# A change to a kernel

A Trainium2 kernel in Tile. Each change is traced through the code before it is run; then its result is given, and at the end why.

## The inputs

From the reference program:

~~~python
kernel_name = 'mk_seq_preln_d4_jaxref_r8_30f0a4'
~~~

The reference program's inputs, by name, type and shape:

~~~text
L0_attn_x: float32 [16, 256, 128]
L0_attn_gamma: float32 [128]
L0_attn_w_q: float32 [128, 1024]
L0_attn_w_kv: float32 [128, 2048]
L0_attn_null_kv: float32 [16, 4, 64]
L0_attn_q_scale: float32 [64]
L0_attn_k_scale: float32 [64]
L0_attn_w_out: float32 [1024, 128]
L0_ffn_w1: float32 [128, 512]
L0_ffn_b1: float32 [512]
L0_ffn_w2: float32 [512, 128]
L0_ffn_b2: float32 [128]
L1_attn_Wc_down: float32 [128, 64]
L1_attn_Wq_up: float32 [64, 128]
L1_attn_Wkv_up: float32 [64, 16]
L1_attn_Wc_proj: float32 [128, 128]
L1_ffn_w1_w: float32 [512, 128]
L1_ffn_w1_s: float32 [512]
L1_ffn_w2_w: float32 [512, 128]
L1_ffn_w2_s: float32 [512]
L1_ffn_h1_w: float32 [512, 512]
L1_ffn_h1_s: float32 [512]
L1_ffn_h2_w: float32 [512, 512]
L1_ffn_h2_s: float32 [512]
L1_ffn_w3_w: float32 [128, 512]
L1_ffn_w3_s: float32 [128]
L2_attn_W_qkv: float32 [128, 3072]
L2_attn_b_qkv: float32 [3072]
L2_attn_W_out: float32 [1024, 128]
L2_attn_b_out: float32 [128]
L2_ffn_gate_w: float32 [8, 128]
L2_ffn_gate_b: float32 [8]
L2_ffn_w1: float32 [8, 512, 128]
L2_ffn_b1: float32 [8, 512]
L2_ffn_w2: float32 [8, 128, 512]
L2_ffn_b2: float32 [8, 128]
L3_attn_w_in: float32 [384, 128]
L3_attn_b_in: float32 [384]
L3_attn_w_out: float32 [128, 128]
L3_attn_b_out: float32 [128]
L3_ffn_W_r: float32 [128, 128]
L3_ffn_W_k: float32 [128, 128]
L3_ffn_W_v: float32 [128, 128]
L3_ffn_mu_r: float32 [128]
L3_ffn_mu_k: float32 [128]
~~~

## The kernel

This version passes the check below. Parts that the changes do not touch are left out, as marked.

~~~python
import math
from contextlib import ExitStack
import concourse.bass as bass
import concourse.tile as tile
from concourse import mybir
from concourse.masks import make_identity
from concourse._compat import with_exitstack
F32 = mybir.dt.float32
U32 = mybir.dt.uint32
AF = mybir.ActivationFunctionType
ALU = mybir.AluOpType
AX = mybir.AxisListType
P = 128
B, T, D = 16, 256, 128
NH = 16
# ... lines 16 to 33 left out
def _offsets(spec):
    at, o = {}, 0
    for name, n in spec:
        at[name] = (o, o + n)
# ... lines 38 to 40 left out
def preln_d4_kernel(ctx: ExitStack, tc: tile.TileContext, x_in, vecs, rows, bv2, nullk, nullv,
                    wa0, wlat, wb1, wa2, wb2, gatew, moeb2, wa3, out):
    nc = tc.nc
    PSUM = bass.MemoryType.PSUM
    cp = ctx.enter_context(tc.tile_pool(name="const", bufs=1))
    xp = ctx.enter_context(tc.tile_pool(name="x", bufs=1))
    wp = ctx.enter_context(tc.tile_pool(name="weights", bufs=1))
    lnp = ctx.enter_context(tc.tile_pool(name="ln", bufs=2))
    pss = ctx.enter_context(tc.tile_pool(name="ps_s", bufs=4, space=PSUM))
    pst = ctx.enter_context(tc.tile_pool(name="ps_t", bufs=3, space=PSUM))
    pso = ctx.enter_context(tc.tile_pool(name="ps_o", bufs=1, space=PSUM))
    def bank(pool, tag):
        return pool.tile([P, 512], F32, tag=tag, name=tag)
# ... lines 54 to 62 left out
    def load(spec, src, tag, parts=P, by=1):
        at, n = _offsets(spec)
        t = wp.tile([parts, n], F32, tag=tag, name=f"w_{tag}")
        for a, z in at.values():
            step = max(1024, (z - a) // by)
# ... lines 68 to 94 left out
    ident = cp.tile([P, P], F32, tag="ident", name="ident")
# ... lines 96 to 107 left out
    def causal(tag, window):
        m = cp.tile([P, 384], F32, tag=tag, name=tag)
        nc.gpsimd.memset(m, 0.0)
        nc.gpsimd.affine_select(out=m[:, 0:128], in_=m[:, 0:128], compare_op=ALU.is_ge, fill=NEG,
                                base=0, pattern=[[-1, 128]], channel_multiplier=1)
        nc.gpsimd.affine_select(out=m[:, 128:384], in_=m[:, 128:384], compare_op=ALU.is_ge, fill=NEG,
                                base=128, pattern=[[-1, 256]], channel_multiplier=1)
        if window:
# ... lines 116 to 130 stand in the diff
            dve(n)
# ... lines 132 to 156 stand in the diff
            nc.tensor.transpose(ps[:, i * P:(i + 1) * P], xn[:, i, :], ident)
        return ps
    def mm(o, lhsT, rhs, start=True, stop=True, **kw):
        nc.tensor.matmul(o, lhsT, rhs, start=start, stop=stop, **kw)
    def x_of(b):
        return xg[b // 2][:, (b % 2) * 2:(b % 2) * 2 + 2, :]
    def tok_major_add(b, y):
        nc.vector.tensor_tensor(x_of(b), y[:, 0:256].rearrange("p (c d) -> p c d", d=D), x_of(b), ALU.add)
        dve(256)
    def to_xnT(pool, xn, nt, gamma=None):
        ps = transposed(xn, nt)
        xnT = pool.tile([P, nt * P], F32, tag="xnT", name="xnT")
        if gamma is not None:
            act(xnT, ps[:, 0:nt * P], AF.Copy, nt * P, scale=gamma)
# ... lines 171 to 245 stand in the diff
        o_ps = bank(pso, "o")
        for pair in range(2):
            for k, (kc, q0, at) in enumerate(blocks):
                for j in range(2):
                    hj = 2 * pair + j
                    h = 4 * u + hj
                    mm(o_ps[j * 64:j * 64 + 64, pair * 256 + q0:pair * 256 + 256], V[:, kc, h * 64:(h + 1) * 64],
                       pT[:, hj, at:at + 256 - q0], k == 0 and pair == 0, k == len(blocks) - 1,
                       skip_group_check=True)
        evac(OT[:, 2 * u:2 * u + 2, :], o_ps.rearrange("p (c q) -> p c q", c=2))
    def wide_out(b, tiles, w_out, more=None):
        y = bank(pst, "t")
        OT = tiles["OT"]
        for qc in range(2):
            for c in range(8):
                mm(y[:, qc * P:(qc + 1) * P], OT[:, c, qc * P:(qc + 1) * P], w_out[:, c * D:(c + 1) * D],
                   c == 0, c == 7 and more is None)
            if more is not None:
                more(y, qc)
        tok_major_add(b, y)
    def narrow_keys(pool, KT):
        KM = pool.tile([P, 4, 256], F32, tag="KM", name="KM")
# ... lines 268 to 275 stand in the diff
            r = slice(32 * g, 32 * g + 32)
            if u == 0:
# ... lines 278 to 308 stand in the diff
        qc = 0 if u == 0 else 1
        for k in range(4):
            hh, kc = (k, 0) if u == 0 else (2 * u - 2 + k // 2, k % 2)
            a = (256 if hh == 3 else 0) + qc * P
            for g in range(4):
                mm(o_ps[32 * g:32 * g + 32, a:a + P], st["V"](kc, g, hh), pT[:, k, g * P:(g + 1) * P],
                   u == 0 and k == 0, u == 2 and k == 3, skip_group_check=True)
        if u == 2:
            oT = pool.tile([P, 512], F32, tag="oT", name="oT")
            evac(oT, o_ps)
            st["oT"] = oT
    def narrow_out1(pool, b, st):
        t = bank(pst, "t")
        for i in range(4):
            nc.tensor.transpose(t[:, i * P:(i + 1) * P], st["oT"][:, i * P:(i + 1) * P], ident)
        t5 = t.rearrange("p (s q g r) -> p s q g r", s=2, q=2, g=4)
        rs = pool.tile([P, 2, 4, 4], F32, tag="rsum", name="rsum")
        o_sb = pool.tile([P, 2, 4, 4, 8], F32, tag="o_sb", name="o_sb")
        for q in range(2):
            nc.vector.reciprocal(rs[:, q, :, 0:3], t5[:, 0, q, :, 24:27])
            nc.vector.reciprocal(rs[:, q, :, 3:4], t5[:, 1, q, :, 24:25])
            nc.vector.tensor_tensor(o_sb[:, q, :, 0:3, :],
                                    t5[:, 0, q, :, 0:24].rearrange("p g (h d) -> p g h d", d=8),
                                    rs[:, q, :, 0:3].unsqueeze(3).broadcast_to([P, 4, 3, 8]), ALU.mult)
            nc.vector.tensor_tensor(o_sb[:, q, :, 3, :], t5[:, 1, q, :, 0:8],
                                    rs[:, q, :, 3:4].broadcast_to([P, 4, 8]), ALU.mult)
            dve(460)
        st["o_sb"] = o_sb
    def narrow_out2(pool, b, st):
        t = bank(pst, "t")
        for qc in range(2):
            nc.tensor.transpose(t[:, qc * P:(qc + 1) * P],
                                st["o_sb"][:, qc].rearrange("p g h d -> p (g h d)"), ident)
        st["yT"] = pool.tile([P, 256], F32, tag="yT", name="yT")
        evac(st["yT"], t[:, 0:256], 256)
    def narrow_out3(b, st, w_out):
        y = bank(pst, "t")
        for qc in range(2):
            mm(y[:, qc * P:(qc + 1) * P], st["yT"][:, qc * P:(qc + 1) * P], w_out)
        tok_major_add(b, y)
    with tc.tile_pool(name="a0c", bufs=1) as ac, tc.tile_pool(name="a0", bufs=2) as ap:
        wqkv = w0[:, w0_at["qkv"][0]:w0_at["qkv"][1]]
# ... lines 351 to 356 left out
        bias = ac.tile([P, NH, 258], F32, tag="bias", name="bias")
# ... lines 358 to 360 left out
        kqs = ac.tile([P, 1], F32, tag="kqs", name="kqs")
        nc.vector.scalar_tensor_tensor(kqs, vec("qs"), 8.0, vec("ks"), ALU.mult, ALU.mult)
        nsq = ac.tile([16, 2, 64], F32, tag="nsq", name="nsq")
        nc.vector.tensor_tensor(nsq, nk_raw, nk_raw, ALU.mult)
        nss = ac.tile([16, 2], F32, tag="nss", name="nss")
        nc.vector.tensor_reduce(nss, nsq, AX.X, ALU.add)
        nc.vector.tensor_scalar(nss, nss, 1e-24, None, ALU.max)
        rsqrt(nss, 2)
        nkn = ac.tile([16, 2, 64], F32, tag="nkn", name="nkn")
        nc.vector.tensor_tensor(nkn, nk_raw, nss.unsqueeze(2).broadcast_to([16, 2, 64]), ALU.mult)
        nk_ps = bank(pst, "t")
        nc.tensor.transpose(nk_ps[:, 0:16], nkn.rearrange("p j d -> p (j d)"), ident[0:16, 0:16])
        nkT = ac.tile([P, 8, 2], F32, tag="nkT", name="nkT")
        nc.vector.tensor_scalar(nkT.rearrange("p c n -> p (c n)"), nk_ps[:, 0:16], kqs, None, ALU.mult)
        nv_ps = bank(pst, "t")
        for c in range(8):
            mm(nv_ps[0:32, 0:D], nv_sb[:, c, :], wout[:, c * D:(c + 1) * D], c == 0, c == 7)
# ... lines 378 to 386 stand in the diff
            V = ap.tile([P, 2, 1024], F32, tag="V", name="V")
            pn = ap.tile([P, 2, 16, 2], F32, tag="pn", name="pn")
# ... lines 389 to 462 stand in the diff
                nc.tensor.transpose(t[0:32, qc * P:(qc + 1) * P],
                                    st["pn"][:, qc].rearrange("p h n -> p (h n)"), ident)
            st["pnT"] = ap.tile([32, 256], F32, tag="pnT", name="pnT")
            evac(st["pnT"], t[0:32, 0:256], 256)
# ... lines 467 to 473 stand in the diff
            x = xg[g]
            xnT = to_xnT(fp, layernorm(x, 4), 4)
            nc.gpsimd.tensor_tensor(x, x, row_over("f0b2", 4), ALU.add)
            hT = fp.tile([P, 4, 512], F32, tag="hT", name="hT")
            for c in range(4):
                ps = bank(pss, "s")
                mm(ps, w0[:, o1 + c * P:o1 + (c + 1) * P], xnT)
                nc.scalar.activation(hT[:, c, :], ps, AF.Gelu, bias=vec("f0b1", c))
            y = bank(pst, "t")
            for i in range(4):
                for c in range(4):
                    mm(y[:, i * P:(i + 1) * P], hT[:, c, i * P:(i + 1) * P],
                       w0[:, o2 + c * D:o2 + (c + 1) * D], c == 0, c == 3)
            nc.vector.tensor_tensor(x, y.rearrange("p (c d) -> p c d", d=D), x, ALU.add)
    with tc.tile_pool(name="a1c", bufs=1) as ac, tc.tile_pool(name="a1", bufs=2) as ap:
        mask1 = causal("mask1", False)
        wdown = w0[:, w0_at["down"][0]:w0_at["down"][1]]
        wproj = w0[:, w0_at["proj"][0]:w0_at["proj"][1]]
        lq, lk, lv = wl_at["q"], wl_at["k"], wl_at["v"]
        ones1 = ac.tile([P, 4, 32], F32, tag="ones1", name="ones1")
        nc.gpsimd.memset(ones1, 0.0)
# ... lines 495 to 503 stand in the diff
            mm(ps[0:64, 0:256], wdown, xnT)
            lat = ap.tile([64, 256], F32, tag="lat", name="lat")
            evac(lat, ps[0:64, 0:256], 256)
            yield
            QT = ap.tile([P, 256], F32, tag="QT", name="QT")
            KT = ap.tile([P, 256], F32, tag="KT", name="KT")
            ps = bank(pst, "t")
            mm(ps[:, 0:256], wl[:, lq[0]:lq[1]], lat)
            mm(ps[:, 256:512], wl[:, lk[0]:lk[1]], lat)
            act(QT, ps[:, 0:256], AF.Copy, 256, scale=1.0 / math.sqrt(8.0))
            evac(KT, ps[:, 256:512], 256)
            st.update(QT=QT, KM=narrow_keys(ap, KT))
            yield
            V = ap.tile([P, 2, 4, 32], F32, tag="V", name="V")
            ps = bank(pst, "t")
            for i in range(2):
                mm(ps[:, i * P:(i + 1) * P], lat[:, i * P:(i + 1) * P], wl[:, lv[0]:lv[1]])
            nc.vector.tensor_tensor(V, ps[:, 0:256].rearrange("p (c h d) -> p c h d", c=2, h=4),
                                    ones1.unsqueeze(1).broadcast_to([P, 2, 4, 32]), ALU.add)
# ... lines 523 to 538 stand in the diff
        for g in range(8):
            x = xg[g]
            xnT = to_xnT(fp, layernorm(x, 4), 4)
            hT = fp.tile([P, 4, 512], F32, tag="hT", name="hT")
            for c in range(4):
                pa = bank(pss, "s")
                mm(pa, w1[:, at["w1"] + c * P:at["w1"] + (c + 1) * P], xnT)
                pb = bank(pss, "s")
                mm(pb, w1[:, at["w2"] + c * P:at["w2"] + (c + 1) * P], xnT)
                sl = fp.tile([P, 512], F32, tag="silu", name="silu")
                nc.scalar.activation(sl, pa, AF.Silu, scale=vec("f1s1", c))
                nc.vector.scalar_tensor_tensor(hT[:, c, :], pb, vec("f1s2", c), sl, ALU.mult, ALU.mult)
            for name, s in (("h1", "f1h1"), ("h2", "f1h2")):
                nT = fp.tile([P, 4, 512], F32, tag=name, name=name)
                for o in range(4):
                    ps = bank(pss, "s")
                    for c in range(4):
                        a = at[name] + c * 512 + o * P
                        mm(ps, w1[:, a:a + P], hT[:, c, :], c == 0, c == 3)
                    nc.scalar.activation(nT[:, o, :], ps, AF.Gelu, scale=vec(s, o))
                hT = nT
            y = bank(pst, "t")
            for i in range(4):
                for c in range(4):
                    a = at["w3"] + c * D
                    mm(y[:, i * P:(i + 1) * P], hT[:, c, i * P:(i + 1) * P], w1[:, a:a + D],
                       c == 0, c == 3)
            ys = fp.tile([P, 4, D], F32, tag="ys", name="ys")
            nc.vector.tensor_tensor(ys, y.rearrange("p (c d) -> p c d", d=D), row_over("f1s3", 4), ALU.mult)
            nc.gpsimd.tensor_tensor(x, x, ys, ALU.add)
    w3, w3_at = load(WB2, wb2, "wB")
    with tc.tile_pool(name="a2c", bufs=1) as ac, tc.tile_pool(name="a2", bufs=2) as ap:
        bv = ac.tile([P, 1024], F32, tag="bv", name="bv")
        nc.scalar.dma_start(out=bv, in_=bv2.broadcast_to([P, 1024]))
# ... lines 573 to 582 stand in the diff
            V = ap.tile([P, 2, 1024], F32, tag="V", name="V")
            st.update(QT=QT, KT=KT, V=V)
            yield
            for c in range(8):
                ps = bank(pst, "t")
                mm(ps[:, 0:256], wqkv[:, c * P:(c + 1) * P], xnT)
                mm(ps[:, 256:512], wqkv[:, 1024 + c * P:1024 + (c + 1) * P], xnT)
                nc.vector.tensor_scalar(QT[:, c, :], ps[:, 0:256], vec("a2bq", c), 0.125, ALU.add, ALU.mult)
                dve(320)
                act(KT[:, c, :], ps[:, 256:512], AF.Identity, 256, bias=vec("a2bk", c))
                yield
            for i in range(2):
                for c in range(2):
                    ps = bank(pst, "t")
                    mm(ps, xnT[:, i * P:(i + 1) * P], wqkv[:, 2048 + c * 512:2048 + (c + 1) * 512])
                    nc.vector.tensor_tensor(V[:, i, c * 512:(c + 1) * 512], ps,
                                            bv[:, c * 512:(c + 1) * 512], ALU.add)
# ... lines 600 to 618 stand in the diff
        for g in range(8):
            x = xg[g]
            xnT = to_xnT(fp, layernorm(x, 4), 4)
            lg_ps = bank(pso, "o")
            for i in range(4):
                mm(lg_ps[:, i * 8:(i + 1) * 8], xnT[:, i * P:(i + 1) * P], gw_sb)
            lg = fp.tile([P, 4, 8], F32, tag="lg", name="lg")
            nc.vector.tensor_tensor(lg, lg_ps[:, 0:32].rearrange("p (c e) -> p c e", e=8),
                                    row_over("gb", 4), ALU.add)
# ... lines 628 to 645 left out
            for e in range(8):
# ... lines 647 to 657 left out
                for i in range(4):
                    for c in range(4):
                        a = e2 + (e * 4 + c) * D
                        mm(y[:, i * P:(i + 1) * P], hT[:, c, i * P:(i + 1) * P], w3[:, a:a + D],
                           c == 0, c == 3)
                for i in range(4):
                    nc.vector.scalar_tensor_tensor(x[:, i, :], y[:, i * P:(i + 1) * P], oh[:, i, e:e + 1],
                                                   x[:, i, :], ALU.mult, ALU.add)
    with tc.tile_pool(name="a3c", bufs=1) as ac, tc.tile_pool(name="a3", bufs=2) as ap:
        mask3 = causal("mask3", True)
        at = {k: a for k, (a, _) in w4_at.items()}
        VP = []
        for k in range(2):
            t = ac.tile([P, 2, 4, 4, 32], F32, tag=f"VP{k}", name=f"VP{k}")
            nc.gpsimd.memset(t, 0.0)
            for hh in range(4):
# ... lines 674 to 683 stand in the diff
            KT = ap.tile([P, 256], F32, tag="KT", name="KT")
            ps = bank(pst, "t")
            mm(ps[:, 0:256], w4[:, at["q"]:at["q"] + P], xnT)
            mm(ps[:, 256:512], w4[:, at["k"]:at["k"] + P], xnT)
            nc.vector.tensor_scalar(QT, ps[:, 0:256], vec("a3bq"), 1.0 / math.sqrt(8.0), ALU.add, ALU.mult)
            act(KT, ps[:, 256:512], AF.Identity, 256, bias=vec("a3bk"))
            dve(320)
            st.update(QT=QT, KM=narrow_keys(ap, KT))
            yield
            V = ap.tile([P, 2, D], F32, tag="V", name="V")
            ps = bank(pst, "t")
            for i in range(2):
                mm(ps[:, i * P:(i + 1) * P], xnT[:, i * P:(i + 1) * P], w4[:, at["v"]:at["v"] + D])
            nc.vector.tensor_tensor(V, ps[:, 0:256].rearrange("p (c d) -> p c d", d=D),
                                    row_over("a3bv", 2), ALU.add)
            dve(256)
            vp = VP[b % 2]
            V4 = V.rearrange("p c (g h d) -> p c g h d", g=4, h=4)
            for hh in range(4):
                a = 8 * (hh % 3)
# ... lines 704 to 719 stand in the diff
            ps = transposed(layernorm(x, 4), 4)
            xs = fp.tile([P, 2, 257], F32, tag="xs", name="xs")
            nc.gpsimd.memset(xs[:, :, 0:1], 0.0)
            evac(xs[:, :, 1:257], ps.rearrange("p (b t) -> p b t", b=2))
# ... lines 724 to 728 left out
            nc.vector.scalar_tensor_tensor(xk, df, vec("muk"), prev, ALU.mult, ALU.add)
            nc.vector.scalar_tensor_tensor(xr, df, vec("mur"), prev, ALU.mult, ALU.add)
            k_ps = bank(pss, "s")
            mm(k_ps, w4[:, at["fk"]:at["fk"] + D], xk.rearrange("p b t -> p (b t)"))
# ... lines 733 to 750 left out
def _pack(i):
# ... lines 752 to 754 left out
    def chunks(w):
# ... lines 756 to 801 left out
def kernel(**inputs):
# ... lines 803 to 809 left out
    for name, a in _pack({k: _np.asarray(v) for k, v in inputs.items()}).items():
        arrays[f"in_{name}_dram"] = a
        args.append(nc.dram_tensor(f"in_{name}_dram", a.shape, _mybir.dt.from_np(a.dtype), kind="ExternalInput").ap())
    args.append(nc.dram_tensor("out_0_dram", (B, T, D), F32, kind="ExternalOutput").ap())
# ... lines 814 to 817 left out
~~~

## The check

Each version is built for the chip and then run in the instruction-level simulator with its race detector on. The run must end, and the outputs must be finite and agree with the reference within bounds. A version can fail by a data race, a semaphore race, a deadlock, NaN or inf, wrong values, a read of memory that it has not written, or a refusal by the build. The simulator fills memory that was never written with NaN and refuses most reads of bytes that still belong to an earlier tile. Tile gives a tile its slot at its first write; tiles of one tag take their slots in the order in which the code first writes them, while other ready work may be reordered; a deadlock over slots is found when the kernel is built.

## Change 1, to the kernel above

~~~diff
--- before.py
+++ after.py
@@ -116,15 +116,14 @@
             nc.gpsimd.affine_select(out=m[:, 128:384], in_=m[:, 128:384], compare_op=ALU.is_ge,
                                     fill=NEG, base=0, pattern=[[1, 256]], channel_multiplier=-1)
         return m
-    PE_ORDER = {mybir.EngineType.PE}
     load_ns = {"act": 0.0, "dve": 0.0}
     def act(out_ap, in_ap, func, n, **kw):
-        load_ns["act"] += n / 1.2 + 150 + (93 if "accum_out" in kw else 0)
+        load_ns["act"] += n / 1.2 + 70 + (93 if "accum_out" in kw else 0)
         return nc.scalar.activation(out_ap, in_ap, func, **kw)
     def dve(n):
-        load_ns["dve"] += n / 0.96 + 70
+        load_ns["dve"] += n * 1.04 + 70
     def evac(out_ap, in_ap, n=512):
-        if load_ns["act"] + n / 1.2 <= load_ns["dve"] + n / 0.96:
+        if load_ns["act"] + n / 1.2 <= load_ns["dve"] + n * 1.04:
             load_ns["act"] += n / 1.2 + 60
             nc.scalar.copy(out_ap, in_ap)
         else:
@@ -132,25 +131,30 @@
             nc.vector.tensor_copy(out_ap, in_ap)
     def rsqrt(t, n):
         nc.gpsimd.tensor_tensor(t, t, mhalf[:t.shape[0]].broadcast_to([t.shape[0], n]), ALU.pow)
-    def layernorm(src, nt, times=1):
+    def ln_stats(src, nt, times=1):
         st = lnp.tile([P, 4, 6], F32, tag="ln_st", name="ln_st", bufs=3)
         mv = lnp.tile([P, 4, 2], F32, tag="ln_mv", name="ln_mv", bufs=3)
         rs = lnp.tile([P, 4], F32, tag="ln_rs", name="ln_rs", bufs=3)
-        xn = lnp.tile([P, 4, D], F32, tag="ln_xn", name="ln_xn")
         for i in range(nt):
             nc.vector.bn_stats(st[:, i, :], src[:, i, :])
             nc.vector.bn_aggr(mv[:, i, :], st[:, i, :])
-            dve(280)
+            dve(200)
         if times == 1:
             nc.gpsimd.tensor_scalar(rs[:, 0:nt], mv[:, 0:nt, 1], LN_EPS, 1.0, ALU.add, ALU.mult)
         else:
             nc.gpsimd.tensor_scalar(rs[:, 0:nt], mv[:, 0:nt, 1], 1.0 + LN_EPS, LN_EPS * LN_EPS, ALU.mult, ALU.add)
         rsqrt(rs[:, 0:nt], nt)
+        return mv, rs
+    def ln_apply(src, nt, stats):
+        mv, rs = stats
+        xn = lnp.tile([P, 4, D], F32, tag="ln_xn", name="ln_xn")
         for i in range(nt):
             nc.vector.tensor_scalar(xn[:, i, :], src[:, i, :], mv[:, i, 0:1], rs[:, i:i + 1],
                                     ALU.subtract, ALU.mult)
             dve(180)
         return xn
+    def layernorm(src, nt, times=1):
+        return ln_apply(src, nt, ln_stats(src, nt, times))
     def transposed(xn, nt):
         ps = bank(pst, "t")
         for i in range(nt):
@@ -171,75 +175,87 @@
         else:
             evac(xnT, ps[:, 0:nt * P], nt * P)
         return xnT
-    def run(prep, scores, turns, products, finish, nu, lag, steps):
-        todo, ready, kept = [], {}, {}
+    def run(prep, finish, scores, first, second, late, turn, products, nu, lag=2):
+        state, units, ends = {}, {}, []
         total = B * nu
-        for _ in prep(0, ready.setdefault(0, {})):
+        for _ in prep(0, state.setdefault(0, {})):
             pass
-        with tc.manual_schedule(engines=PE_ORDER):
+        with tc.manual_schedule():
             for n in range(total + lag):
+                b, u = divmod(n, nu)
+                m = n - lag
                 if n < total:
-                    b, u = divmod(n, nu)
-                    if u == 0 and b + 1 < B:
-                        todo += list_steps(prep(b + 1, ready.setdefault(b + 1, {})), steps)
-                    left = nu - u
-                    kept[n] = scores(b, u, ready[b])
-                else:
-                    left = 1
-                share = -(-len(todo) // left) if left else len(todo)
-                m = n - lag
-                if m < 0:
-                    for _ in range(share):
-                        todo.pop(0)()
-                    continue
-                b, u = divmod(m, nu)
-                chunks = turns(b, u, ready[b], kept[m])
-                for k, chunk in enumerate(chunks):
-                    chunk()
-                    want = share * (k + 1) // len(chunks) - share * k // len(chunks)
-                    for _ in range(want):
-                        todo.pop(0)()
-                products(b, u, ready[b], kept.pop(m))
-                if u == nu - 1:
-                    st = ready.pop(b)
-                    todo[:0] = [lambda b=b, st=st, f=f: f(b, st) for f in finish]
-            for f in todo:
+                    if u == 0:
+                        gen, done = prep(b + 1, state.setdefault(b + 1, {})) if b + 1 < B else None, 0
+                    units[n] = scores(b, u, state[b])
+                for k in range(4):
+                    if n < total:
+                        first(units[n], k)
+                    if m >= 0:
+                        turn(units[m], k)
+                    if ends:
+                        ends.pop(0)()
+                    if gen is not None:
+                        want = min(prep.steps, (4 * u + k + 1) * prep.steps // (4 * nu - 1))
+                        while done < want:
+                            next(gen)
+                            done += 1
+                    if n < total:
+                        second(units[n], k)
+                    if late is not None:
+                        late(units.get(n), units.get(n - 1), k)
+                if m >= 0:
+                    mb, mu = divmod(m, nu)
+                    products(units.pop(m))
+                    if mu == nu - 1:
+                        st = state.pop(mb)
+                        ends += [lambda f=f, b=mb, st=st: f(b, st) for f in finish]
+            for f in ends:
                 f()
-    def list_steps(gen, count):
-        return [lambda: next(gen, None) for _ in range(count)]
-    def wide_scores(pool, u, widths, K, softmax):
+    def counted(n):
+        def mark(f):
+            f.steps = n
+            return f
+        return mark
+    def wide_scores(pool, u, widths, st):
         sums = pool.tile([P, 8], F32, tag="sums", name="sums", bufs=4)
         rs = pool.tile([P, 8], F32, tag="rsum", name="rsum", bufs=4)
-        n = widths[-1][1]
-        probs = pool.tile([P, 4, n], F32, tag="probs", name="probs", bufs=2)
+        probs = pool.tile([P, 4, widths[-1][1]], F32, tag="probs", name="probs", bufs=3)
+        banks = []
         for pair in range(2):
             s = [bank(pss, "s"), bank(pss, "s")]
+            banks += s
             for qc, (a, z) in enumerate(widths):
                 for j in range(2):
                     r = slice(j * 64, j * 64 + 64)
                     hp = 2 * u + pair
-                    mm(s[j][:, a:z], K["QT"][r, hp, qc * P:(qc + 1) * P], K["KT"][r, hp, 0:z - a])
-            for j in range(2):
-                softmax(4 * u + 2 * pair + j, s[j], probs[:, 2 * pair + j, :],
-                        sums[:, (2 * pair + j) * 2:(2 * pair + j) * 2 + 2])
+                    mm(s[j][:, a:z], st["QT"][r, hp, qc * P:(qc + 1) * P], st["KT"][r, hp, 0:z - a])
+        return dict(u=u, st=st, s=banks, probs=probs, sums=sums, rs=rs, nm={})
+    def wide_late(widths, after=None):
+        def late(unit, before, k):
+            pair, un = (0, unit) if k == 3 else (1, before) if k == 1 else (0, None)
+            if un is None:
+                return
             c = slice(pair * 4, pair * 4 + 4)
-            nc.vector.reciprocal(rs[:, c], sums[:, c])
+            nc.vector.reciprocal(un["rs"][:, c], un["sums"][:, c])
             dve(4)
             for j in range(2):
+                pr = un["probs"][:, 2 * pair + j, :]
                 for qc, (a, z) in enumerate(widths):
-                    k = (2 * pair + j) * 2 + qc
-                    nc.gpsimd.tensor_scalar(probs[:, 2 * pair + j, a:z], probs[:, 2 * pair + j, a:z],
-                                            rs[:, k:k + 1], 1.0, ALU.mult, ALU.mult)
-        return probs
-    def wide_turns(pool, probs, starts):
-        pT = pool.tile([P, 4, len(starts) * P], F32, tag="pT", name="pT", bufs=1)
-        def turn(hj):
-            t = bank(pst, "t")
-            for i, s in enumerate(starts):
-                nc.tensor.transpose(t[:, i * P:(i + 1) * P], probs[:, hj, s:s + P], ident)
-            evac(pT[:, hj, :], t[:, 0:len(starts) * P], len(starts) * P)
-        return pT, [lambda hj=hj: turn(hj) for hj in range(4)]
-    def wide_products(pool, u, tiles, pT, blocks, bufs):
+                    i = (2 * pair + j) * 2 + qc
+                    nc.gpsimd.tensor_scalar(pr[:, a:z], pr[:, a:z], un["rs"][:, i:i + 1], 1.0, ALU.mult, ALU.mult)
+            if pair == 1 and after is not None:
+                after(un)
+        return late
+    def wide_turn(pool, un, hj, starts):
+        if hj == 0:
+            un["pT"] = pool.tile([P, 4, len(starts) * P], F32, tag="pT", name="pT", bufs=1)
+        t = bank(pst, "t")
+        for i, s in enumerate(starts):
+            nc.tensor.transpose(t[:, i * P:(i + 1) * P], un["probs"][:, hj, s:s + P], ident)
+        evac(un["pT"][:, hj, :], t[:, 0:len(starts) * P], len(starts) * P)
+    def wide_products(pool, un, blocks, bufs):
+        u, tiles, pT = un["u"], un["st"], un["pT"]
         if u == 0:
             tiles["OT"] = pool.tile([P, 8, 256], F32, tag="OT", name="OT", bufs=bufs)
         V, OT = tiles["V"], tiles["OT"]
@@ -268,8 +284,7 @@
         nc.gpsimd.tensor_tensor(KM, KT.unsqueeze(1).broadcast_to([P, 4, 256]),
                                 owner.unsqueeze(2).broadcast_to([P, 4, 256]), ALU.mult)
         return KM
-    def narrow_scores(pool, u, st, mask):
-        probs = pool.tile([P, 4, 512], F32, tag="probs", name="probs", bufs=3)
+    def narrow_scores(pool, u, st):
         QT, KM = st["QT"], st["KM"]
         s = [bank(pss, "s") for _ in range(4)]
         for g in range(4):
@@ -278,31 +293,31 @@
                 mm(s[g], QT[r, 0:128], KM[r, :, 0:128])
             else:
                 mm(s[g], QT[r, 128:256], KM[r, 2 * u - 2:2 * u, :])
-        nh, w = (4, 128) if u == 0 else (2, 256)
-        m = mask[:, 0:128] if u == 0 else mask[:, 128:384]
+        probs = pool.tile([P, 4, 512], F32, tag="probs", name="probs", bufs=3)
+        return dict(u=u, st=st, s=s, probs=probs, nm={})
+    def narrow_first(pool, un, g, mask):
+        nh, w = (4, 128) if un["u"] == 0 else (2, 256)
+        m = mask[:, 0:128] if un["u"] == 0 else mask[:, 128:384]
+        nm = un["nm"][g] = pool.tile([P, 4], F32, tag="nm", name="nm", bufs=12)
+        for j in range(nh):
+            c = slice(j * w, (j + 1) * w)
+            nc.vector.tensor_tensor_reduce(un["probs"][:, g, c], un["s"][g][:, c], m, -1.0, 3.0e38,
+                                           ALU.add, ALU.min, nm[:, j:j + 1])
+            dve(w)
+    def narrow_second(un, g):
+        nh, w = (4, 128) if un["u"] == 0 else (2, 256)
+        for j in range(nh):
+            c = slice(j * w, (j + 1) * w)
+            act(un["probs"][:, g, c], un["probs"][:, g, c], AF.Exp, w + 120, bias=un["nm"][g][:, j:j + 1], scale=-1.0)
+    def narrow_turn(pool, un, k):
+        if k == 0:
+            un["pT"] = pool.tile([P, 4, 512], F32, tag="pT", name="pT", bufs=1)
+        t = bank(pst, "t")
         for g in range(4):
-            mx = pool.tile([P, 4], F32, tag="mx", name="mx", bufs=8)
-            nm = pool.tile([P, 4], F32, tag="nm", name="nm", bufs=8)
-            for j in range(nh):
-                c = slice(j * w, (j + 1) * w)
-                nc.vector.tensor_tensor_reduce(probs[:, g, c], s[g][:, c], m, 1.0, -3.0e38, ALU.add, ALU.max,
-                                               mx[:, j:j + 1])
-                dve(w)
-            nc.vector.tensor_scalar(nm[:, 0:nh], mx[:, 0:nh], -1.0, None, ALU.mult)
-            dve(4)
-            for j in range(nh):
-                c = slice(j * w, (j + 1) * w)
-                act(probs[:, g, c], probs[:, g, c], AF.Exp, w + 40, bias=nm[:, j:j + 1])
-        return probs
-    def narrow_turns(pool, u, probs):
-        pT = pool.tile([P, 4, 512], F32, tag="pT", name="pT", bufs=2)
-        def turn(k):
-            t = bank(pst, "t")
-            for g in range(4):
-                nc.tensor.transpose(t[:, g * P:(g + 1) * P], probs[:, g, k * P:(k + 1) * P], ident)
-            evac(pT[:, k, :], t)
-        return pT, [lambda k=k: turn(k) for k in range(4)]
-    def narrow_products(pool, u, st, pT):
+            nc.tensor.transpose(t[:, g * P:(g + 1) * P], un["probs"][:, g, k * P:(k + 1) * P], ident)
+        evac(un["pT"][:, k, :], t)
+    def narrow_products(pool, un):
+        u, st, pT = un["u"], un["st"], un["pT"]
         if u == 0:
             st["o"] = bank(pso, "o")
         o_ps = st["o"]
@@ -378,9 +393,12 @@
         nv_out = ac.tile([32, D], F32, tag="nv_out", name="nv_out")
         nc.vector.tensor_copy(nv_out, nv_ps[0:32, 0:D])
         parts0 = ((0, 130), (130, 388))
-        steps_of = 22
+        @counted(17)
         def prep(b, st):
-            xn = layernorm(x_of(b), 2, times=2)
+            stats = ln_stats(x_of(b), 2, times=2)
+            yield
+            xn = ln_apply(x_of(b), 2, stats)
+            yield
             xnT = to_xnT(ap, xn, 2, gamma=vec("gamma"))
             QT = ap.tile([P, 8, 256], F32, tag="QT", name="QT")
             KT = ap.tile([P, 8, 258], F32, tag="KT", name="KT")
@@ -389,74 +407,85 @@
             st.update(QT=QT, KT=KT, V=V, pn=pn)
             nc.gpsimd.tensor_copy(KT[:, :, 0:2], nkT)
             ss = ap.tile([P, 4, 16], F32, tag="ss", name="ss")
-            raws = []
-            yield
-            for i in range(2):
-                for which in range(2):
-                    n = 2 * i + which
-                    raw = ap.tile([P, 1024], F32, tag=f"raw{n}", name=f"raw{n}", bufs=1)
-                    raws.append(raw)
-                    for c in range(2):
-                        ps = bank(pst, "t")
-                        mm(ps, xnT[:, i * P:(i + 1) * P],
-                           wqkv[:, (2 * which + c) * 512:(2 * which + c + 1) * 512])
-                        half = raw[:, c * 512:(c + 1) * 512]
-                        evac(half, ps)
-                        sq = ap.tile([P, 512], F32, tag="sq", name="sq", bufs=1)
-                        act(sq, half, AF.Square, 552)
-                        nc.vector.tensor_reduce(ss[:, n, c * 8:(c + 1) * 8],
-                                                sq.rearrange("p (h d) -> p h d", d=64), AX.X, ALU.add)
-                        dve(512)
-                        if c == 1:
-                            nc.vector.tensor_scalar(ss[:, n, :], ss[:, n, :], 1e-24, None, ALU.max)
-                            rsqrt(ss[:, n, :], 16)
-                            raw3 = raw.rearrange("p (h d) -> p h d", d=64)
-                            nc.vector.tensor_tensor(raw3, raw3,
-                                                    ss[:, n, :].unsqueeze(2).broadcast_to([P, 16, 64]), ALU.mult)
-                            dve(1050)
-                        yield
-            for i in range(2):
-                for c in range(2):
-                    ps = bank(pst, "t")
-                    mm(ps, xnT[:, i * P:(i + 1) * P], wqkv[:, 2048 + c * 512:2048 + (c + 1) * 512])
-                    evac(V[:, i, c * 512:(c + 1) * 512], ps)
-                    yield
-            for i in range(2):
-                for which in range(2):
-                    raw = raws[2 * i + which]
-                    for c in range(0, 8, 4):
-                        t = bank(pst, "t")
-                        for k in range(4):
-                            nc.tensor.transpose(t[:, k * P:(k + 1) * P],
-                                                raw[:, (c + k) * P:(c + k + 1) * P], ident)
-                        t3 = t.rearrange("p (c q) -> p c q", c=4)
-                        if which == 0:
-                            evac(QT[:, c:c + 4, i * P:(i + 1) * P], t3)
-                        else:
-                            act(KT[:, c:c + 4, 2 + i * P:2 + (i + 1) * P], t3, AF.Copy, 512, scale=kqs)
-                        yield
+            raws = [ap.tile([P, 1024], F32, tag=f"raw{n}", name=f"raw{n}", bufs=1) for n in range(4)]
+            yield
+            def project(n, c):
+                i, which = divmod(n, 2)
+                ps = bank(pst, "t")
+                mm(ps, xnT[:, i * P:(i + 1) * P], wqkv[:, (2 * which + c) * 512:(2 * which + c + 1) * 512])
+                half = raws[n][:, c * 512:(c + 1) * 512]
+                evac(half, ps)
+                sq = ap.tile([P, 512], F32, tag="sq", name="sq", bufs=2)
+                act(sq, half, AF.Square, 540)
+                return sq
+            def sums(n, c, sq):
+                nc.vector.tensor_reduce(ss[:, n, c * 8:(c + 1) * 8], sq.rearrange("p (h d) -> p h d", d=64),
+                                        AX.X, ALU.add)
+                dve(512)
+                if c == 1:
+                    nc.vector.tensor_scalar(ss[:, n, :], ss[:, n, :], 1e-24, None, ALU.max)
+                    rsqrt(ss[:, n, :], 16)
+            def scaled(n, c):
+                r = raws[n][:, c * 512:(c + 1) * 512].rearrange("p (h d) -> p h d", d=64)
+                nc.vector.tensor_tensor(r, r, ss[:, n, c * 8:(c + 1) * 8].unsqueeze(2).broadcast_to([P, 8, 64]),
+                                        ALU.mult)
+                dve(512)
+            def values(k):
+                i, c = divmod(k, 2)
+                ps = bank(pst, "t")
+                mm(ps, xnT[:, i * P:(i + 1) * P], wqkv[:, 2048 + c * 512:2048 + (c + 1) * 512])
+                evac(V[:, i, c * 512:(c + 1) * 512], ps)
+            def turned(n, c):
+                i, which = divmod(n, 2)
+                t = bank(pst, "t")
+                for k in range(4):
+                    nc.tensor.transpose(t[:, k * P:(k + 1) * P], raws[n][:, (4 * c + k) * P:(4 * c + k + 1) * P], ident)
+                t3 = t.rearrange("p (c q) -> p c q", c=4)
+                if which == 0:
+                    evac(QT[:, 4 * c:4 * c + 4, i * P:(i + 1) * P], t3)
+                else:
+                    act(KT[:, 4 * c:4 * c + 4, 2 + i * P:2 + (i + 1) * P], t3, AF.Copy, 540, scale=kqs)
+            sq = {}
+            order = (
+                "p00", "p01 s00", "p10 s01", "p11 s10", "p20 s11", "p21 s20 m00", "p30 s21 m01 t00",
+                "p31 s30 t01 m10", "s31 m11 v0 t10", "t11 v1 m20", "v2 t20 m21", "t21 v3 m30", "m31 t30", "t31",
+            )
+            for step in order:
+                for what in step.split():
+                    n, c = int(what[1]), int(what[2:] or 0)
+                    if what[0] == "p":
+                        sq[n, c] = project(n, c)
+                    elif what[0] == "s":
+                        sums(n, c, sq[n, c])
+                    elif what[0] == "m":
+                        scaled(n, c)
+                    elif what[0] == "t":
+                        turned(n, c)
+                    else:
+                        values(n)
+                yield
         def scores(b, u, st):
-            def softmax(h, s, pr, sums):
-                mx = ap.tile([P, 2], F32, tag="mx", name="mx", bufs=4)
-                nm = ap.tile([P, 2], F32, tag="nm", name="nm", bufs=4)
-                for qc, (a, z) in enumerate(parts0):
-                    nc.vector.tensor_tensor_reduce(pr[:, a:z], s[:, a:z], bias[:, h, 258 - (z - a):258],
-                                                   1.0, -3.0e38, ALU.add, ALU.max, mx[:, qc:qc + 1])
-                    dve(z - a)
-                nc.vector.tensor_scalar(nm, mx, -1.0, None, ALU.mult)
-                dve(2)
-                for qc, (a, z) in enumerate(parts0):
-                    act(pr[:, a:z], pr[:, a:z], AF.Exp, z - a + 40, bias=nm[:, qc:qc + 1],
-                        accum_out=sums[:, qc:qc + 1])
-            probs = wide_scores(ap, u, parts0, st, softmax)
+            return wide_scores(ap, u, parts0, st)
+        def first(un, k):
+            nm = un["nm"][k] = ap.tile([P, 2], F32, tag="nm", name="nm", bufs=8)
             for qc, (a, z) in enumerate(parts0):
-                nc.gpsimd.tensor_copy(st["pn"][:, qc, 4 * u:4 * u + 4, :], probs[:, :, a:a + 2])
-            return probs
-        def turns(b, u, st, probs):
-            st["pT"], chunks = wide_turns(ap, probs, (2, 132, 260))
-            return chunks
-        def products(b, u, st, probs):
-            wide_products(ap, u, st, st["pT"], ((0, 0, 0), (1, P, 256)), 1)
+                nc.vector.tensor_tensor_reduce(un["probs"][:, k, a:z], un["s"][k][:, a:z],
+                                               bias[:, 4 * un["u"] + k, 258 - (z - a):258],
+                                               -1.0, 3.0e38, ALU.add, ALU.min, nm[:, qc:qc + 1])
+                dve(z - a)
+        def second(un, k):
+            pr = un["probs"][:, k, :]
+            for qc, (a, z) in enumerate(parts0):
+                i = 2 * k + qc
+                act(pr[:, a:z], pr[:, a:z], AF.Exp, z - a + 110, bias=un["nm"][k][:, qc:qc + 1], scale=-1.0,
+                    accum_out=un["sums"][:, i:i + 1])
+        def nulls_kept(un):
+            for qc, (a, z) in enumerate(parts0):
+                nc.gpsimd.tensor_copy(un["st"]["pn"][:, qc, 4 * un["u"]:4 * un["u"] + 4, :], un["probs"][:, :, a:a + 2])
+        def turn(un, k):
+            wide_turn(ap, un, k, (2, 132, 260))
+        def products(un):
+            wide_products(ap, un, ((0, 0, 0), (1, P, 256)), 1)
         def out_nulls(b, st):
             t = bank(pst, "t")
             for qc in range(2):
@@ -467,7 +496,7 @@
         def out_y(b, st):
             wide_out(b, st, wout, lambda y, qc: mm(y[:, qc * P:(qc + 1) * P],
                                                    st["pnT"][:, qc * P:(qc + 1) * P], nv_out, False, True))
-        run(prep, scores, turns, products, (out_nulls, out_y), 4, 1, steps_of)
+        run(prep, (out_nulls, out_y), scores, first, second, wide_late(parts0, nulls_kept), turn, products, 4)
     with tc.tile_pool(name="f0", bufs=2) as fp:
         o1, o2 = w0_at["w1"][0], w0_at["w2"][0]
         for g in range(8):
@@ -495,9 +524,12 @@
         for hh in range(4):
             c = 24 + (hh if hh < 3 else 0)
             nc.gpsimd.memset(ones1[:, hh, c:c + 1], 1.0)
-        steps_of = 4
+        @counted(6)
         def prep(b, st):
-            xn = layernorm(x_of(b), 2)
+            stats = ln_stats(x_of(b), 2)
+            yield
+            xn = ln_apply(x_of(b), 2, stats)
+            yield
             xnT = to_xnT(ap, xn, 2)
             yield
             ps = bank(pst, "t")
@@ -523,16 +555,10 @@
             dve(256)
             st["V"] = lambda kc, g, hh: V[:, kc, hh, :]
             yield
-        def scores(b, u, st):
-            return narrow_scores(ap, u, st, mask1)
-        def turns(b, u, st, probs):
-            st["pT", u], chunks = narrow_turns(ap, u, probs)
-            return chunks
-        def products(b, u, st, probs):
-            narrow_products(ap, u, st, st.pop(("pT", u)))
-        run(prep, scores, turns, products,
-            (lambda b, st: narrow_out1(ap, b, st), lambda b, st: narrow_out2(ap, b, st),
-             lambda b, st: narrow_out3(b, st, wproj)), 3, 1, steps_of)
+        run(prep, (lambda b, st: narrow_out1(ap, b, st), lambda b, st: narrow_out2(ap, b, st),
+                   lambda b, st: narrow_out3(b, st, wproj)),
+            lambda b, u, st: narrow_scores(ap, u, st), lambda un, k: narrow_first(ap, un, k, mask1),
+            narrow_second, None, lambda un, k: narrow_turn(ap, un, k), lambda un: narrow_products(ap, un), 3)
     w2, w2_at = load(WA2, wa2, "wA")
     with tc.tile_pool(name="f1", bufs=2) as fp:
         at = {k: a for k, (a, _) in w1_at.items()}
@@ -573,10 +599,13 @@
         wqkv = w2[:, w2_at["qkv"][0]:w2_at["qkv"][1]]
         wout2 = w2[:, w2_at["out"][0]:w2_at["out"][1]]
         parts2 = ((0, 256), (256, 512))
-        steps_of = 13
+        @counted(15)
         def prep(b, st):
-            xn = layernorm(x_of(b), 2)
+            stats = ln_stats(x_of(b), 2)
+            yield
+            xn = ln_apply(x_of(b), 2, stats)
             nc.gpsimd.tensor_tensor(x_of(b), x_of(b), row_over("a2bo", 2), ALU.add)
+            yield
             xnT = to_xnT(ap, xn, 2)
             QT = ap.tile([P, 8, 256], F32, tag="QT", name="QT")
             KT = ap.tile([P, 8, 256], F32, tag="KT", name="KT")
@@ -600,19 +629,23 @@
                     dve(512)
                     yield
         def scores(b, u, st):
-            def softmax(h, s, pr, sums):
-                nm = ap.tile([P, 2], F32, tag="nm", name="nm", bufs=4)
-                nc.vector.tensor_reduce(nm, s.rearrange("p (q k) -> p q k", q=2), AX.X, ALU.max, negate=True)
+            return wide_scores(ap, u, parts2, st)
+        def first(un, k):
+            for h in ((0, 1), (2,), (3,), ())[k]:
+                nm = un["nm"][h] = ap.tile([P, 2], F32, tag="nm", name="nm", bufs=8)
+                nc.vector.tensor_reduce(nm, un["s"][h].rearrange("p (q k) -> p q k", q=2), AX.X, ALU.max, negate=True)
                 dve(512)
+        def second(un, k):
+            for h in ((0, 1), (2,), (3,), ())[k]:
                 for qc, (a, z) in enumerate(parts2):
-                    act(pr[:, a:z], s[:, a:z], AF.Exp, 256, bias=nm[:, qc:qc + 1], accum_out=sums[:, qc:qc + 1])
-            return wide_scores(ap, u, parts2, st, softmax)
-        def turns(b, u, st, probs):
-            st["pT"], chunks = wide_turns(ap, probs, (0, 256, 128, 384))
-            return chunks
-        def products(b, u, st, probs):
-            wide_products(ap, u, st, st["pT"], ((0, 0, 0), (1, 0, 256)), 2)
-        run(prep, scores, turns, products, (lambda b, st: wide_out(b, st, wout2),), 4, 1, steps_of)
+                    i = 2 * h + qc
+                    act(un["probs"][:, h, a:z], un["s"][h][:, a:z], AF.Exp, 330, bias=un["nm"][h][:, qc:qc + 1],
+                        accum_out=un["sums"][:, i:i + 1])
+        def turn(un, k):
+            wide_turn(ap, un, k, (0, 256, 128, 384))
+        def products(un):
+            wide_products(ap, un, ((0, 0, 0), (1, 0, 256)), 2)
+        run(prep, (lambda b, st: wide_out(b, st, wout2),), scores, first, second, wide_late(parts2), turn, products, 4)
     w4, w4_at = load(WA3, wa3, "wA")
     with tc.tile_pool(name="f2", bufs=2) as fp:
         e1, e2 = w3_at["w1"][0], w3_at["w2"][0]
@@ -674,10 +707,13 @@
                 c = 24 + (hh if hh < 3 else 0)
                 nc.gpsimd.memset(t[:, :, :, hh, c:c + 1], 1.0)
             VP.append(t)
-        steps_of = 3
+        @counted(5)
         def prep(b, st):
-            xn = layernorm(x_of(b), 2)
+            stats = ln_stats(x_of(b), 2)
+            yield
+            xn = ln_apply(x_of(b), 2, stats)
             nc.gpsimd.tensor_tensor(x_of(b), x_of(b), row_over("a3bo", 2), ALU.add)
+            yield
             xnT = to_xnT(ap, xn, 2)
             yield
             QT = ap.tile([P, 256], F32, tag="QT", name="QT")
@@ -704,16 +740,10 @@
                 nc.gpsimd.tensor_copy(vp[:, :, :, hh, a:a + 8], V4[:, :, :, hh, :])
             st["V"] = lambda kc, g, hh: vp[:, kc, g, hh, :]
             yield
-        def scores(b, u, st):
-            return narrow_scores(ap, u, st, mask3)
-        def turns(b, u, st, probs):
-            st["pT", u], chunks = narrow_turns(ap, u, probs)
-            return chunks
-        def products(b, u, st, probs):
-            narrow_products(ap, u, st, st.pop(("pT", u)))
-        run(prep, scores, turns, products,
-            (lambda b, st: narrow_out1(ap, b, st), lambda b, st: narrow_out2(ap, b, st),
-             lambda b, st: narrow_out3(b, st, w4[:, at["out"]:at["out"] + D])), 3, 1, steps_of)
+        run(prep, (lambda b, st: narrow_out1(ap, b, st), lambda b, st: narrow_out2(ap, b, st),
+                   lambda b, st: narrow_out3(b, st, w4[:, at["out"]:at["out"] + D])),
+            lambda b, u, st: narrow_scores(ap, u, st), lambda un, k: narrow_first(ap, un, k, mask3),
+            narrow_second, None, lambda un, k: narrow_turn(ap, un, k), lambda un: narrow_products(ap, un), 3)
     with tc.tile_pool(name="f3", bufs=2) as fp:
         for g in range(8):
             x = xg[g]
~~~

### Trace

1. Hunks in order.
 - Cost constants in `act`, `dve` and `evac`.
 - `layernorm` is split into `ln_stats` and `ln_apply` (tags ln_st, ln_mv, ln_rs with 3 slots, ln_xn with 2).
 - `run` is rewritten: lag 2, `tc.manual_schedule()` with no engine set, and prep generators advanced by `next(gen)`.
 - Wide units: `probs` 2 to 3 slots, normalisation moved to `wide_late`, `wide_turn` per head.
 - Narrow units: `mx` goes, `nm` has 12 slots, `pT` goes from 2 slots to 1, sign-flipped reduce.
 - a0: prep reordered by strings, `sq` 1 to 2 slots. a1, a2 and a3: prep gains two yields.

2. Cost constants. They only steer `evac` between ScalarE and VectorE, both of which may read PSUM by the Trainium skill's PSUM page. This closes.

3. Do the step counts match the yields? `want` reaches `prep.steps` when 4u+k+1 = 4nu-1, which is the last unit at k=2.
 - a0: stats, apply and raws give 3 yields, and `order` has 14 strings: 17 = `counted(17)`.
 - a1: stats, apply, xnT, lat, KM, V = 6.
 - a2: 2+1+8+4 = 15.
 - a3: stats, apply, xnT, KM, V = 5.
 No StopIteration arises and no tail is skipped. Each `next` runs the code before its yield, so all operands of batch b+1 exist before `scores(b+1, 0, ...)`. At b=15 `gen` is None, and it stays so for n ≥ total.

4. `units` lookups. At n=0, `units.get(-1)` is None and `late` returns. `units.pop(m)` takes n-2 at the end of a trip, so n-1 is present at k=1. At n=total, k=1 normalises pair 1 of the last unit; k=3 gets None. `turn` for that unit runs at total+1. The final `for f in ends` runs the last finishes.

5. a0 order. Is any value read before it is made?
 - s00 follows p01, s01 follows p10. `rsqrt` for n=0 is at s01 (string 3), m00 at string 6, m01 then t00 at 7, t01 at 8.
 - n=1: s11 at 5, m10 at 8, m11 then t10 at 9, t11 at 10.
 - n=2: s21 at 7, m20 at 10, t20 then m21 at 11, t21 at 12. t20 reads columns 0:512, which m20 scaled.
 - n=3: s31 at 9, m30 at 12, m31 then t30 at 13, t31 at 14.
 The four `values` calls stand at 9 to 12. Squares are taken before scaling. All operands exist.

6. Slots under an all-engine program order: does a first write come, in code order, before the last access of the slot's former owner?
 - `sq`, 2 slots: p10 is the third tile and needs s00, one string earlier. p11 needs s01, p20 needs s10, p21 needs s11, p30 needs s20, p31 needs s21; each is earlier.
 - `raw`, 1 slot: p00 of the next batch follows t31.
 - `probs`, 3 slots: unit n first writes in trip n; unit n-3 was last read by `turn` in trip n-1.
 - `pT`, 1 slot: `turn` k=0 of trip n follows `products` at the end of trip n-1, narrow and wide alike.
 - `nm` wide, 8 slots: four per unit, two units, each consumed in its own trip. Narrow has 12.
 - `sums` and `rsum`, 4 slots: the last use is in trip n+1.
 - PSUM "s", 4 banks: unit n's matmuls need unit n-1's banks read; a0 and narrow read them in `first`, a2 in `first` and `second` for heads (0,1), 2, 3, all within trip n-1.
 - "t", 3 banks: every user evacuates within its own step.

7. Longer-lived buffers with lag 2.
 - a0 `OT`, 1 slot: batch b first writes at the end of trip 4b+2. Batch b-1's finishes are queued at the end of 4b+1 and run in trip 4b+2 at k=0 (`out_nulls`) and k=1 (`out_y`), before that write.
 - `V`, 2 slots: batch b+2 takes b's slot; b's last `products` is at trip 4b+5. In a0, v0 is `next` number 12, and x·17//15 ≥ 12 first at x=11, trip 4b+6. In a2 it is number 12 at x=12, also 4b+6.
 - a1 `V`: the sixth `next` comes at x=11, trip 3b+5; the last read is in trip 3b+4.
 - a3 `VP[b % 2]`: same counts, and the fifth `next` is also at x=11. The old reads precede the overwrite in code.
 - `KT` in a0: its null columns are rewritten by `next` 3 at trip 4b+4; the last scores of b are at 4b+3.
 - Narrow `o` bank: evacuated at u=2, before the next u=0 products.
 No cycle in the printed order: running the code serially satisfies every slot wait.

8. Sign change. The reduce now takes scale -1.0, start 3.0e38, `ALU.add`, `ALU.min`. If the scaled sum is both stored and reduced, probs = -(s+m) and nm = -max. Then Exp with `scale=-1.0` and bias nm gives exp(s+m-max), since the Trainium skill's ScalarE page has func(scale·in+bias). A masked entry becomes large positive, loses the minimum and gives exp of a large negative, 0. Both uses, a0 and narrow, flip consistently. a2 keeps `negate=True` and no scale.

9. `wide_late`. k=3 follows `second` for k=3, so heads 0 and 1 have sums; k=1 of the next trip serves heads 2 and 3. Columns 0:4 and 4:8 match index (2·pair+j)·2+qc. `nulls_kept` runs after pair 1, so all four heads are normalised when `pn` is copied, and `out_nulls` comes after unit 3's products, later still. `turn` at n+2 reads normalised probs. All GpSimd operands are in SBUF.

10. Residual add. In a2 and a3 the GpSimd add of the bias row into `x_of(b)` follows `ln_apply` in code, so the norm reads the old x. This closes.

11. Space in a0. Growth: probs 4·388·4 = 6208 B, sq 2048 B, less the small `mx`. Printed a0 tiles: xnT 2048, QT 16384, KT 16512, V 16384, pn+ss 1024, raw 16384, sq 4096, probs 18624, small 512, pT 6144, OT 8192, pnT 2048: 108352. a0c is about 19.2 KB with bias 16512. x 16384 and ln about 4.6 KB. Weights and constants stand partly in left-out lines; from the indices used, roughly 54 KB plus 10 KB. The sum lies close to the ≈208 KiB (212992 B) of the Trainium skill's SBUF page, about 211.7 KB by this estimate, under by a little. It cannot be settled exactly. a2 grows by 8320 B, but its pool is smaller (about 101 KB plus bv 4 KB) and stays clear.

12. Weighing. Nothing printed produces a wrong value, an unordered access or a slot cycle. The riskiest new access is the normalised read of pair 1 in `wide_turn`, closed by `(1, before) if k == 1` one trip earlier. The single `OT` slot closes by the finishes at k=0 and k=1. The remaining risk is the a0 space total and the unprinted default of `manual_schedule()`. The forecast is a pass, with a space refusal as the alternative.

Verdict before the run: it passes the check (chance of passing: 80 in 100).

### Result

The version passed the check. It also gave the right result on a Trainium2 chip.

## Why change 1 passed

A near version deadlocked:

~~~text
DeadlockException: Deadlock detected!
Tile w_wA_13121 (needed by I-13122, InstDMACopy from kernel.py::69) is waiting for a slot of tag 'wA' of pool 'weights' (bufs=1); all of that tag's slots are held by w_wA_94.
Tile w_wB_14120 (needed by I-14121, InstDMACopy from kernel.py::69) is waiting for a slot of tag 'wB' of pool 'weights' (bufs=1); all of that tag's slots are held by w_wB_113.
Tile V_800 (needed by I-838, InstTensorCopy from kernel.py::128) is waiting for a slot of tag 'V' (without tag= or offset=, a tile's tag is its name) of pool 'a0' (bufs=2); all of that tag's slots are held by V_218, V_394.
[cut]
~~~

From that version to this one (the hunks that bear on the fault; 2 others are left out):

~~~diff
--- before.py
+++ after.py
@@ -186,7 +186,6 @@
                 m = n - lag
                 if n < total:
-                    if u == 0 and b + 1 < B:
-                        gen = prep(b + 1, state.setdefault(b + 1, {}))
-                        todo += [lambda gen=gen: next(gen)] * prep.steps
+                    if u == 0:
+                        gen, done = prep(b + 1, state.setdefault(b + 1, {})) if b + 1 < B else None, 0
                     units[n] = scores(b, u, state[b])
                 for k in range(4):
@@ -195,7 +194,11 @@
                     if m >= 0:
                         turn(units[m], k)
-                    left = 4 * (nu - u) - k - 1 if n < total else 1
-                    for _ in range(-(-len(todo) // max(left, 1))):
-                        todo.pop(0)()
+                    if ends:
+                        ends.pop(0)()
+                    if gen is not None:
+                        want = min(prep.steps, (4 * u + k + 1) * prep.steps // (4 * nu - 1))
+                        while done < want:
+                            next(gen)
+                            done += 1
                     if n < total:
                         second(units[n], k)
@@ -391,5 +394,5 @@
         nc.vector.tensor_copy(nv_out, nv_ps[0:32, 0:D])
         parts0 = ((0, 130), (130, 388))
-        @counted(22)
+        @counted(17)
         def prep(b, st):
             stats = ln_stats(x_of(b), 2, times=2)
@@ -443,34 +446,23 @@
                 else:
                     act(KT[:, 4 * c:4 * c + 4, 2 + i * P:2 + (i + 1) * P], t3, AF.Copy, 540, scale=kqs)
-            for n in range(4):
-                sq0 = project(n, 0)
-                if n >= 2:
-                    turned(n - 2, 0)
+            sq = {}
+            order = (
+                "p00", "p01 s00", "p10 s01", "p11 s10", "p20 s11", "p21 s20 m00", "p30 s21 m01 t00",
+                "p31 s30 t01 m10", "s31 m11 v0 t10", "t11 v1 m20", "v2 t20 m21", "t21 v3 m30", "m31 t30", "t31",
+            )
+            for step in order:
+                for what in step.split():
+                    n, c = int(what[1]), int(what[2:] or 0)
+                    if what[0] == "p":
+                        sq[n, c] = project(n, c)
+                    elif what[0] == "s":
+                        sums(n, c, sq[n, c])
+                    elif what[0] == "m":
+                        scaled(n, c)
+                    elif what[0] == "t":
+                        turned(n, c)
+                    else:
+                        values(n)
                 yield
-                sq1 = project(n, 1)
-                sums(n, 0, sq0)
-                if n >= 2:
-                    turned(n - 2, 1)
-                yield
-                values(n)
-                sums(n, 1, sq1)
-                if n >= 1:
-                    scaled(n - 1, 0)
-                yield
-                if n >= 1:
-                    scaled(n - 1, 1)
-            turned(2, 0)
-            yield
-            turned(2, 1)
-            yield
-            scaled(3, 0)
-            yield
-            scaled(3, 1)
-            yield
-            turned(3, 0)
-            yield
-            turned(3, 1)
-            yield
-            yield
         def scores(b, u, st):
             return wide_scores(ap, u, parts0, st)
~~~

The place that could break most easily is `V` in a0: two slots, lag 2, and program order fixed by `tc.manual_schedule()`. Batch b's last `products` stands at the end of trip 4b+5, so batch b+2 must first write `V` after it. Here `"s31 m11 v0 t10"` is the ninth string, so `values(0)` runs in the twelfth `next`. With `(4 * u + k + 1) * prep.steps // (4 * nu - 1)`, that is 11·17//15 = 12: u=2, k=2, trip 4b+6.

The near version had `values(n)` in the third step of each round, so `values(0)` came in the sixth `next` of 22. For batch 2, `-(-len(todo) // max(left, 1))` gave two steps at each of k=0, 1, 2 of trip 4. That is before batch 0's last products in trip 5.

The message fits: `V_800`, needed by I-838, waits while `V_218` and `V_394` hold both slots, likely batches 2, 0 and 1. The wA and wB waits are likely downstream.

The deciding rule is the check's: a tile takes its slot at its first write. The new pacing alone, with the old step list, would still put the sixth `next` at trip 4b+5, k=0, which is too early (not run); the later `v0` decides.

The trace in hindsight. The forecast was right. Step 7 decided it: "v0 is `next` number 12 ... first at x=11, trip 4b+6" against last products at 4b+5; recounted, both hold.

Step 11 is false in its total: "about 211.7 KB by this estimate"; its own addends (108352, 19.2 KB, 16384, 4.6 KB, 54 KB, 10 KB) give about 212.5 KB. The weights and constants in that sum were a guess about left-out lines. The pass settles that space suffices.

Step 12 names the pair 1 read as the riskiest access, but the near run broke at the `V` slot that step 7 had closed. The default of `manual_schedule()`, left open in step 12, caused no failure.

To carry over. When prep steps are reordered or re-paced under a fixed program order, compute the trip of each double-buffered tile's first write and check that it falls after the last read by the batch two earlier, counting the lag.
